# Ordering the two PSUM readers of the router logits bank and the next logits matmul in the MoE routing phase

A Trainium2 kernel in raw Bass, reviewed for correctness before it was run.

## The reference

~~~python
import numpy as np
import jax
import jax.numpy as jnp
def _softmax(x, axis=-1):
    return jax.nn.softmax(x, axis=axis)
def _gelu(x):
    return jax.nn.gelu(x, approximate=True)
def _silu(x):
    return jax.nn.silu(x)
def _sigmoid(x):
    return jax.nn.sigmoid(x)
def _layernorm(x, axis=-1, eps=1e-05):
    m = jnp.mean(x, axis=axis, keepdims=True)
    v = jnp.var(x, axis=axis, keepdims=True)
    return (x - m) / jnp.sqrt(v + eps)
def _scatter_add(tgt, idx, src, axis=0):
    return tgt.at[idx].add(src)
def _segment_sum(src, seg, n):
    return jax.ops.segment_sum(src, seg, n)
kernel_name = 'mk_hybrid_d1_jaxref_r8_6d8276'
def setup_inputs(seed: int=0):
    np.random.seed(seed)
    _w = jnp.asarray
    def _L0_attn_a_setup():
        import jax, jax.numpy as jnp
        import numpy as np
        B, T, C = (8, 128, 256)
        def wkv(time_decay, time_first, k, v):
            w = -jnp.exp(time_decay)
            u = time_first
            b, t, c = k.shape
            k_t = jnp.transpose(k, (1, 0, 2))
            v_t = jnp.transpose(v, (1, 0, 2))
            def step(carry, kv):
                p, q, o = carry
                kt, vt = kv
                no = jnp.maximum(o, u + kt)
                A = jnp.exp(o - no)
                Bc = jnp.exp(u + kt - no)
                y = (A * p + Bc * vt) / (A * q + Bc)
                no2 = jnp.maximum(w + o, kt)
                A2 = jnp.exp(w + o - no2)
                B2 = jnp.exp(kt - no2)
                return ((A2 * p + B2 * vt, A2 * q + B2, no2), y)
            init = (jnp.zeros((b, c), k.dtype), jnp.zeros((b, c), k.dtype), jnp.full((b, c), -1e+38, k.dtype))
            _, y = jax.lax.scan(step, init, (k_t, v_t))
            return jnp.transpose(y, (1, 0, 2))
        key = jax.random.key(seed)
        k1, k2, k3, k4, k5 = jax.random.split(key, 5)
        x = jax.random.normal(k1, (B, T, C), dtype=jnp.float32)
        W_rvk = jax.random.normal(k2, (3 * C, C), dtype=jnp.float32) / np.sqrt(C).astype(np.float32)
        W_out = jax.random.normal(k3, (C, C), dtype=jnp.float32) / np.sqrt(C).astype(np.float32)
        time_decay = jax.random.normal(k4, (C,), dtype=jnp.float32) * 0.1
        time_first = jax.random.normal(k5, (C,), dtype=jnp.float32) * 0.1
        return {'x': x, 'W_rvk': W_rvk, 'W_out': W_out, 'time_decay': time_decay, 'time_first': time_first}
    _L0_attn_a_in = _L0_attn_a_setup()
    def _L0_attn_b_setup():
        import jax, jax.numpy as jnp
        import numpy as np
        B, S, HID, QK, H = (2, 256, 256, 256, 16)
        DK, DV = (QK // H, HID // H)
        EPS = 1e-05
        key = jax.random.key(seed)
        ks = jax.random.split(key, 8)
        sd = 1.0 / np.sqrt(HID)
        inp = {'x': jax.random.normal(ks[0], (B, S, HID), jnp.float32), 'wq': jax.random.normal(ks[1], (HID, QK), jnp.float32) * sd, 'bq': jnp.zeros((QK,), jnp.float32), 'wk': jax.random.normal(ks[2], (HID, QK), jnp.float32) * sd, 'bk': jnp.zeros((QK,), jnp.float32), 'wv': jax.random.normal(ks[3], (HID, HID), jnp.float32) * sd, 'bv': jnp.zeros((HID,), jnp.float32), 'wg': jax.random.normal(ks[4], (HID, HID), jnp.float32) * sd, 'bg': jnp.zeros((HID,), jnp.float32), 'wo': jax.random.normal(ks[5], (HID, HID), jnp.float32) * sd, 'bo': jnp.zeros((HID,), jnp.float32), 'gn_w': jnp.ones((HID,), jnp.float32), 'gn_b': jnp.zeros((HID,), jnp.float32), 'gamma': 1.0 - jnp.exp(jnp.linspace(-np.log(32.0), -np.log(512.0), H)).astype(jnp.float32)}
        return inp
    _L0_attn_b_in = _L0_attn_b_setup()
    def _L0_ffn_setup():
        import jax, jax.numpy as jnp
        import numpy as np
        B, T, D = (2, 128, 256)
        E, F, K = (64, 64, 4)
        S, HS = (2, 64 * 4)
        key = jax.random.key(seed)
        ks = jax.random.split(key, 9)
        s = 0.02
        f32 = jnp.float32
        return {'x': jax.random.normal(ks[0], (B, T, D), f32), 'router_w': jax.random.normal(ks[1], (D, E), f32) * s, 'router_bias': jnp.zeros((E,), f32), 'wg': jax.random.normal(ks[2], (E, D, F), f32) * s, 'wu': jax.random.normal(ks[3], (E, D, F), f32) * s, 'wd': jax.random.normal(ks[4], (E, F, D), f32) * s, 'swg': jax.random.normal(ks[5], (S, D, HS), f32) * s, 'swu': jax.random.normal(ks[6], (S, D, HS), f32) * s, 'swd': jax.random.normal(ks[7], (S, HS, D), f32) * s}
    _L0_ffn_in = _L0_ffn_setup()
    _d = {'L0_attn_a_x': _L0_attn_a_in['x'], 'L0_attn_a_W_rvk': _L0_attn_a_in['W_rvk'], 'L0_attn_a_W_out': _L0_attn_a_in['W_out'], 'L0_attn_a_time_decay': _L0_attn_a_in['time_decay'], 'L0_attn_a_time_first': _L0_attn_a_in['time_first'], 'L0_attn_b_wq': _L0_attn_b_in['wq'], 'L0_attn_b_bq': _L0_attn_b_in['bq'], 'L0_attn_b_wk': _L0_attn_b_in['wk'], 'L0_attn_b_bk': _L0_attn_b_in['bk'], 'L0_attn_b_wv': _L0_attn_b_in['wv'], 'L0_attn_b_bv': _L0_attn_b_in['bv'], 'L0_attn_b_wg': _L0_attn_b_in['wg'], 'L0_attn_b_bg': _L0_attn_b_in['bg'], 'L0_attn_b_wo': _L0_attn_b_in['wo'], 'L0_attn_b_bo': _L0_attn_b_in['bo'], 'L0_attn_b_gn_w': _L0_attn_b_in['gn_w'], 'L0_attn_b_gn_b': _L0_attn_b_in['gn_b'], 'L0_attn_b_gamma': _L0_attn_b_in['gamma'], 'L0_ffn_router_w': _L0_ffn_in['router_w'], 'L0_ffn_router_bias': _L0_ffn_in['router_bias'], 'L0_ffn_wg': _L0_ffn_in['wg'], 'L0_ffn_wu': _L0_ffn_in['wu'], 'L0_ffn_wd': _L0_ffn_in['wd'], 'L0_ffn_swg': _L0_ffn_in['swg'], 'L0_ffn_swu': _L0_ffn_in['swu'], 'L0_ffn_swd': _L0_ffn_in['swd']}
    _x0 = _d['L0_attn_a_x']
    _d['L0_attn_a_x'] = jax.random.normal(jax.random.fold_in(jax.random.key(seed), 1), (4, 1024, 256), dtype=_x0.dtype)
    del _x0
    return _d
def reference(L0_attn_a_x, L0_attn_a_W_rvk, L0_attn_a_W_out, L0_attn_a_time_decay, L0_attn_a_time_first, L0_attn_b_wq, L0_attn_b_bq, L0_attn_b_wk, L0_attn_b_bk, L0_attn_b_wv, L0_attn_b_bv, L0_attn_b_wg, L0_attn_b_bg, L0_attn_b_wo, L0_attn_b_bo, L0_attn_b_gn_w, L0_attn_b_gn_b, L0_attn_b_gamma, L0_ffn_router_w, L0_ffn_router_bias, L0_ffn_wg, L0_ffn_wu, L0_ffn_wd, L0_ffn_swg, L0_ffn_swu, L0_ffn_swd):
    def _L0_attn_a_ref(x, W_rvk, W_out, time_decay, time_first):
        import jax, jax.numpy as jnp
        import numpy as np
        B, T, C = (8, 128, 256)
        def wkv(time_decay, time_first, k, v):
            w = -jnp.exp(time_decay)
            u = time_first
            b, t, c = k.shape
            k_t = jnp.transpose(k, (1, 0, 2))
            v_t = jnp.transpose(v, (1, 0, 2))
            def step(carry, kv):
                p, q, o = carry
                kt, vt = kv
                no = jnp.maximum(o, u + kt)
                A = jnp.exp(o - no)
                Bc = jnp.exp(u + kt - no)
                y = (A * p + Bc * vt) / (A * q + Bc)
                no2 = jnp.maximum(w + o, kt)
                A2 = jnp.exp(w + o - no2)
                B2 = jnp.exp(kt - no2)
                return ((A2 * p + B2 * vt, A2 * q + B2, no2), y)
            init = (jnp.zeros((b, c), k.dtype), jnp.zeros((b, c), k.dtype), jnp.full((b, c), -1e+38, k.dtype))
            _, y = jax.lax.scan(step, init, (k_t, v_t))
            return jnp.transpose(y, (1, 0, 2))
        rvk = jnp.einsum('btc,dc->btd', x, W_rvk)
        r, v, k = jnp.split(rvk, 3, axis=-1)
        y = jax.nn.sigmoid(r) * wkv(time_decay, time_first, k, v)
        return jnp.einsum('btc,dc->btd', y, W_out)
    def _L0_attn_b_ref(x, wq, bq, wk, bk, wv, bv, wg, bg, wo, bo, gn_w, gn_b, gamma):
        import jax, jax.numpy as jnp
        import numpy as np
        B, S, HID, QK, H = (2, 256, 256, 256, 16)
        DK, DV = (QK // H, HID // H)
        EPS = 1e-05
        b, s, hid = x.shape
        h = gamma.shape[0]
        dk = wq.shape[1] // h
        dv = hid // h
        q = (x @ wq + bq).reshape(b, s, h, dk).transpose(0, 2, 1, 3)
        k = (x @ wk + bk).reshape(b, s, h, dk).transpose(0, 2, 1, 3)
        v = (x @ wv + bv).reshape(b, s, h, dv).transpose(0, 2, 1, 3)
        idx = jnp.arange(s)
        diff = idx[:, None] - idx[None, :]
        expn = jnp.maximum(diff, 0).astype(x.dtype)
        dmask = jnp.where(diff >= 0, gamma[:, None, None] ** expn, 0.0)
        scores = jnp.einsum('bhnd,bhmd->bhnm', q, k) * dmask
        ret = jnp.einsum('bhnm,bhmv->bhnv', scores, v)
        mean = ret.mean(axis=(2, 3), keepdims=True)
        var = ((ret - mean) ** 2).mean(axis=(2, 3), keepdims=True)
        norm = (ret - mean) * jax.lax.rsqrt(var + EPS)
        norm = norm * gn_w.reshape(h, dv)[None, :, None, :] + gn_b.reshape(h, dv)[None, :, None, :]
        ro = norm.transpose(0, 2, 1, 3).reshape(b, s, hid)
        gate = jax.nn.silu(x @ wg + bg)
        out = gate * ro @ wo + bo
        return out
    def _L0_ffn_ref(x, router_w, router_bias, wg, wu, wd, swg, swu, swd):
        import jax, jax.numpy as jnp
        import numpy as np
        B, T, D = (2, 128, 256)
        E, F, K = (64, 64, 4)
        S, HS = (2, 64 * 4)
        b, t, d = x.shape
        flat = x.reshape(b * t, d)
        n = flat.shape[0]
        logits = flat @ router_w
        scores = jax.nn.softmax(logits, axis=-1)
        _, topk_idx = jax.lax.top_k(logits + router_bias, K)
        topk_scores = jnp.take_along_axis(scores, topk_idx, axis=-1)
        topk_scores = topk_scores / topk_scores.sum(axis=-1, keepdims=True)
        comb = jnp.zeros((n, E), dtype=flat.dtype).at[jnp.arange(n)[:, None], topk_idx].set(topk_scores)
        g = jax.nn.silu(jnp.einsum('nd,edf->nef', flat, wg))
        u = jnp.einsum('nd,edf->nef', flat, wu)
        routed = jnp.einsum('ne,nef,efd->nd', comb, g * u, wd)
        sg = jax.nn.silu(jnp.einsum('nd,sdh->nsh', flat, swg))
        su = jnp.einsum('nd,sdh->nsh', flat, swu)
        shared = jnp.einsum('nsh,shd->nd', sg * su, swd)
        return (routed + shared).reshape(b, t, d)
    x = L0_attn_a_x
    x = x + _L0_attn_a_ref(_layernorm(x, axis=-1), L0_attn_a_W_rvk, L0_attn_a_W_out, L0_attn_a_time_decay, L0_attn_a_time_first)
    x = x + _L0_ffn_ref(_layernorm(x, axis=-1), L0_ffn_router_w, L0_ffn_router_bias, L0_ffn_wg, L0_ffn_wu, L0_ffn_wd, L0_ffn_swg, L0_ffn_swu, L0_ffn_swd)
    x = x + _L0_attn_b_ref(_layernorm(x, axis=-1), L0_attn_b_wq, L0_attn_b_bq, L0_attn_b_wk, L0_attn_b_bk, L0_attn_b_wv, L0_attn_b_bv, L0_attn_b_wg, L0_attn_b_bg, L0_attn_b_wo, L0_attn_b_bo, L0_attn_b_gn_w, L0_attn_b_gn_b, L0_attn_b_gamma)
    x = x + _L0_ffn_ref(_layernorm(x, axis=-1), L0_ffn_router_w, L0_ffn_router_bias, L0_ffn_wg, L0_ffn_wu, L0_ffn_wd, L0_ffn_swg, L0_ffn_swu, L0_ffn_swd)
    return x
_drawn_inputs = setup_inputs
def setup_inputs(seed=0):
    import zlib
    import numpy as np
    out = dict(_drawn_inputs(seed))
    spreads = {'L0_attn_b_bq': (0.0, 0.1),
     'L0_attn_b_bk': (0.0, 0.1),
     'L0_attn_b_bv': (0.0, 0.1),
     'L0_attn_b_bg': (0.0, 0.1),
     'L0_attn_b_bo': (0.0, 0.1),
     'L0_attn_b_gn_w': (1.0, 0.2),
     'L0_attn_b_gn_b': (0.0, 0.1),
     'L0_ffn_router_bias': (0.0, 0.8)}
    factors = {'L0_attn_a_time_decay': 2.845,
     'L0_attn_a_time_first': 3.613,
     'L0_ffn_router_w': 8.0,
     'L0_ffn_wg': 8.0,
     'L0_ffn_wu': 8.0,
     'L0_ffn_wd': 8.0}
    for name, (base, spread) in spreads.items():
        noise = np.random.default_rng([zlib.crc32(name.encode()), seed]).standard_normal(out[name].shape)
        drawn = base * np.exp(spread * noise) if base else spread * noise
        out[name] = jnp.asarray(drawn.astype(out[name].dtype))
    for name, factor in factors.items():
        out[name] = (out[name] * factor).astype(out[name].dtype)
    return out
~~~

## The kernel before

This version failed with a data race:

~~~text
PsumBankConflict: PSUM bank conflict (core 0): Activation READ(moe1_lg) and the earlier DVE READ(moe1_lg) both use PSUM bank 2, partitions 0-31, and nothing orders them: the earlier instruction is DVE instruction #251 and engine Activation is only synchronized with DVE instructions through #250. Two engines may not access one 2048-byte PSUM bank within the same 32-partition quadrant at the same time, reads included and whether or not their bytes overlap (here partitions 0-127 on DVE and 0-127 on Activation): the bank is one single-ported RAM per partition and the hardware does not arbitrate. On trn2 the NEFF runs to completion and NRT reports TRAINIUM_NC_ERROR_TYPE_PSUM_COLLISION (NRT_EXEC_COMPLETED_WITH_ERR, code 1004), a colliding read can return corrupted data and a colliding Activation or DVE write is mostly dropped; measured for every pairing of a PE write, an Activation read or write and a DVE read or write in one block, clean across quadrants and across banks. Order the two with a semaphore wait, or put them on different banks. (neuron-cc's scheduler fences such pairs, in a pass concourse does not run; Tile serializes the accesses to each PSUM bank.)
Prior Instruction I-2904 : DVE TensorTensor wait:S[moe1_route_lg_full]>=1 out=[dt.float32@arena_set+9984:[[43008, 128], [1, 256]]] in=[dt.float32@moe1_lg_set:[[256, 128], [1, 256]], dt.float32@arena_set+34134:[[43008, 128], [1, 256]]] op=AluOpType.add  update:S[moe1_route_steps]++1
[cut]
~~~

Parts that the change does not touch are left out, as marked.

~~~python
from contextlib import ExitStack
import concourse.bass as bass
from concourse import mybir
P = 128
F32 = mybir.dt.float32
BF16 = mybir.dt.bfloat16
I32 = mybir.dt.int32
U32 = mybir.dt.uint32
ALU = mybir.AluOpType
ACT = mybir.ActivationFunctionType
AX_X = mybir.AxisListType.X
EPS = 1e-5
class Arena:
    def __init__(self, tensor, floats):
        self.tensor, self.floats, self.at = tensor, floats, 0
    def take(self, *shape, at=None):
        n = 1
        for s in shape:
            n *= s
        start = self.at if at is None else at
        assert start + n <= self.floats, (start, n, self.floats)
        if at is None:
# ... lines 23 to 31 left out
class Sems:
# ... lines 33 to 35 left out
    def __call__(self, name):
        if name not in self.known:
            self.known[name] = self.nc.alloc_semaphore(name=f"{self.phase}_{name}")
# ... lines 39 to 58 left out
def time_mix(nc, k, x, w_rvk, w_out, time_decay, time_first):
    B, T, C = x.shape
    TB = T // P
    CH = C // P
    N = 512
    BLK = N // P
    HALVES = B * T // N
    UNITS = HALVES * CH
    RING = 4
    R_MIN = 36.0
# ... lines 69 to 100 left out
    with ExitStack() as ctx:
        sem = Sems(nc, ctx, "mix")
        rkv = [[ctx.enter_context(nc.psum_tensor(f"mix_{g}{c}", [P, N], F32)) for g in "kvr"] for c in range(2)]
        banks = [ctx.enter_context(nc.psum_tensor(f"mix_{g}", [P, N], F32)) for g in ("tp", "op")]
# ... lines 105 to 239 left out
        def _(dve):
# ... lines 241 to 246 left out
            SETUP = 1 + 5 * CH
# ... lines 248 to 299 left out
                    tiles = k.res[:, BLK * g + 2 * j:BLK * g + 2 * j + 2, :]
                    dve.tensor_tensor(tiles, tiles, banks[j][:, :].rearrange("p (j c) -> p j c", c=C), ALU.add)\
                        .then_inc(sem("op_read"), 1)
            statistics(0)
            normalise(0)
            leads()
            statistics(1)
            normalise(1)
            statistics(2)
            differences(0)
            for n in range(UNITS + 3):
                if n + 1 < UNITS:
                    differences(n + 1)
                if n % 2 == 1 and (n + 5) // 2 < HALVES:
                    statistics((n + 5) // 2)
                if n % 2 == 0 and n // 2 + 2 < HALVES:
                    normalise(n // 2 + 2)
                if n < UNITS:
                    states(n)
                if n % 2 == 0 and n >= 4:
                    add_output((n - 4) // 2)
                if 2 <= n < UNITS + 2:
                    outputs(n - 2)
            dve.wait_ge(sem("op_read"), 2 * HALVES)
class Slots:
    NO_PAIR = 2.0
    TAIL = 4
    def __init__(self, nc, tokens, width, experts, choices):
        self.tiles = tokens * choices // P + experts
        self.pairs = tokens * choices
        self.width = width + self.TAIL
        self.x = nc.dram_tensor("slots_x", (self.tiles * P, self.width), F32, kind="Internal").ap()
        self.y = nc.dram_tensor("pairs_y", (self.pairs, width), F32, kind="Internal").ap()
        self.expert = nc.dram_tensor("slots_expert", (self.tiles,), I32, kind="Internal").ap()
class Choices:
    def __init__(self, k, sem, ring):
        self.k, self.sem, self.ring = k, sem, ring
        self.G, self.K = ring.shape[1], ring.shape[2]
        self.y = k.slots.y.rearrange("(t p i) d -> t p i d", p=P, i=self.K)
    def load(self, sp, t):
        if t >= self.G:
            sp.wait_ge(self.sem("added"), 2 * self.K * ((t - self.G) // 2 + 1))
        sp.dma_start(self.ring[:, t % self.G], self.y[t]).then_inc(self.sem(f"in{t % self.G}"), 16)
    def add_pair(self, dve, pair, turn, place):
        k = self.k
        for i in range(self.K):
            for j in range(2):
                if i == 0:
                    dve.wait_ge(self.sem(f"in{place + j}"), 16 * turn + 16)
                else:
                    dve.wait_ge(self.sem("added"), 2 * self.K * pair + 2 * i + j - 1)
                tile = one_tile(k.res, 2 * pair + j)
                weight = k.gate[:, bass.ds(2 * pair + j, 1), i:i + 1].rearrange("p o i -> p (o i)")
                dve.scalar_tensor_tensor(tile, self.ring[:, place + j, i, :], weight, tile, ALU.mult, ALU.add)\
                    .then_inc(self.sem("added"), 1)
    def settled(self, dve, pairs):
        dve.wait_ge(self.sem("added"), 2 * self.K * pairs)
def experts(nc, k, phase, zeroed, router_w, router_bias, w_gu, w_d, sw_gu, sw_d, out=None):
    NT, D = k.res.shape[1], k.res.shape[2]
    E = router_w.shape[1]
    F = w_d.shape[1]
    K = 4
    KH = D // P
    BLK = 4
    N = BLK * P
    NB = NT // BLK
    SH = sw_d.shape[0] // P
    NX = k.slots.tiles
    slots = k.slots
    arena = k.arena
    arena.at = 0
    W = slots.width
    ARING, BRING, TRING, LRING = 5, 3, 3, 3
    xa = arena.take(ARING * BLK, W)
    xb = arena.take(BRING * BLK, W)
    XB_AT = ARING * BLK * W
    XB_END = arena.at
    hot = [arena.take(BLK * K * E // 2).bitcast(BF16).rearrange("p (t e) -> p t e", e=E) for _ in range(LRING)]
    chosen = arena.take(BLK * E // 2).bitcast(BF16)
    biased = arena.take(BLK, E)
    logit = [arena.take(BLK, E) for _ in range(LRING)]
    place = arena.take(BLK, E)
    newer = arena.take(BLK, E)
    picked = arena.take(BLK * K, E)
    ends = arena.take(NB, E)
    sgu = arena.take(KH, 2 * SH * P)
    sd = arena.take(SH, D)
    assert arena.at <= E * D
    wd = arena.take(E, D, at=0)
    arena.at = E * D
    wgu = arena.take(KH, E, 2 * F)
    slot = arena.take(NT, K).bitcast(I32)
    pair = arena.take(NT, K).bitcast(I32)
    gate = k.gate
    expert_row = arena.take(NX).bitcast(I32)
    at_experts = arena.at
    count = arena.take(2, E)
    over = arena.take(E).bitcast(I32)
    rows = arena.take(2, E).bitcast(I32)
    fresh = arena.take(E)
    since = arena.take(E)
    shift = arena.take(E)
    place_of = arena.take(E)
    rows_of = arena.take(E)
    moved = arena.take(E)
    slot_f = arena.take(BLK * K)
    gate_max = arena.take(NT)
    gate_sum = arena.take(NT)
    tile_no = arena.take(2)
    tile_expert = arena.take(2)
    tile_expert_i = arena.take(2).bitcast(I32)
    rw = arena.take(KH, E)
    bias = arena.take(BLK, E)
    stats = arena.take(BLK, 6)
    moments = arena.take(2, BLK, 2)
    rstd = arena.take(2, BLK)
    offset = arena.take(2, BLK)
    best = arena.take(BLK, 8)
    which = arena.take(BLK, 8).bitcast(U32)
    choice = arena.take(BLK * K)
    xnt = arena.take(TRING, KH * N).rearrange("p r (h n) -> p r h n", n=N)
    sg = arena.take(2, N)
    sht = arena.take(2 * SH, N)
    arena.at = at_experts
    XRING, YRING = 8, 4
    xin = arena.take(XRING, 2, W)
    goes_to = arena.take(XRING, 2).bitcast(I32)
    xt = arena.take(2, 2 * KH * P)
    weights = arena.take(2, 2, KH, 2 * F)
    sig = arena.take(2, 2 * P)
    ht = arena.take(2, 2 * P)
    ytile = arena.take(YRING, 2, D)
    arena.at = at_experts
    G = 8
    chosen_y = arena.take(G, K, D)
    AHEAD = 2
    LANDED = 16 * BLK * K // 2
    with ExitStack() as ctx:
        sem = Sems(nc, ctx, phase + "_route")
        tp = ctx.enter_context(nc.psum_tensor(f"{phase}_tp", [P, N], F32))
        down_ps = ctx.enter_context(nc.psum_tensor(f"{phase}_down", [P, 2, D], F32))
        lg = ctx.enter_context(nc.psum_tensor(f"{phase}_lg", [P, BLK, E], F32))
        ranks = ctx.enter_context(nc.psum_tensor(f"{phase}_ranks", [P, 2 * BLK, E], F32))
        gate_ps = [ctx.enter_context(nc.psum_tensor(f"{phase}_gate{i}", [P, N], F32)) for i in range(2)]
        up_ps = [ctx.enter_context(nc.psum_tensor(f"{phase}_up{i}", [P, N], F32)) for i in range(2)]
        block = ctx.enter_context(nc.Block())
        def tiles_of(ring, n, depth):
            return ring[:, BLK * (n % depth):BLK * (n % depth + 1)]
        @block.sync
        def _(sp):
            sp.dma_start(rw, router_w.rearrange("(h p) n -> p h n", p=P)).then_inc(sem("rw"), 16)
            for j in range(BLK):
                sp.dma_start(bias[:, j, :], router_bias.rearrange("(o e) -> o e", o=1).to_broadcast([P, E]))\
                    .then_inc(sem("rw"), 16)
            sp.dma_start(sgu, sw_gu.rearrange("(h p) n -> p h n", p=P)).then_inc(sem("shared_w"), 16)
            sp.dma_start(sd, sw_d.rearrange("(j p) n -> p j n", p=P)).then_inc(sem("shared_w"), 16)
            sp.dma_start(wgu, w_gu.rearrange("(h p) e n -> p h e n", p=P)).then_inc(sem("wgu"), 16)
            def load_down(first, end):
                sp.dma_start(wd[0:F, first:end], w_d[first:end].rearrange("e f d -> f e d")).then_inc(sem("wd"), 16)
            def from_float(at):
                return -(-at // D)
            BW = BLK * W
            assert NB == 8 and ARING == 5 and BRING == 3
            sp.wait_ge(sem("landed_a"), LANDED * (NB - 3))
            load_down(from_float(3 * BW), XB_AT // D)
            sp.wait_ge(sem("tile_expert"), 1)
            sp.dma_start(slots.expert.rearrange("(p j) -> p j", j=2), tile_expert_i[0:NX // 2])\
                .then_inc(sem("expert_out"), 16)
            sp.wait_ge(sem("expert_out"), 16)
            sp.dma_start(expert_row[0:1], slots.expert.rearrange("(o n) -> o n", o=1)).then_inc(sem("expert_in"), 16)
            sp.wait_ge(sem("landed_a"), LANDED * (NB - 2))
            load_down(0, BW // D)
            sp.wait_ge(sem("landed_b"), LANDED * (NB - 2))
            sp.wait_ge(sem("picks_done"), NB)
            sp.wait_ge(sem("down_full"), 2 * NB)
            load_down(from_float(XB_AT + 2 * BW), E)
            sp.wait_ge(sem("landed_a"), LANDED * (NB - 1))
            load_down(BW // D, 2 * BW // D)
            sp.wait_ge(sem("landed_b"), LANDED * (NB - 1))
            load_down(XB_AT // D, (XB_AT + BW) // D)
            sp.wait_ge(sem("landed_a"), LANDED * NB)
            load_down(2 * BW // D, from_float(3 * BW))
            sp.wait_ge(sem("landed_b"), LANDED * NB)
            load_down((XB_AT + BW) // D, from_float(XB_AT + 2 * BW))
            sp.wait_ge(sem("expert_in"), 16)
            sp.wait_ge(sem("wgu"), 16)
            sp.wait_ge(sem("wd"), 7 * 16)
        @block.tensor
        def _(pe):
            def transposes(n, h):
                pe.wait_ge(sem("xn_done"), BLK * (n + 1))
                if n or h:
                    pe.wait_ge(sem("tp_read"), KH * n + h)
                for j in range(BLK):
                    last = pe.transpose(tp[:, j * P:(j + 1) * P], tiles_of(xa, n, ARING)[:, j, h * P:(h + 1) * P],
                                        k.ident[:, :])
                last.then_inc(sem("tp_full"), 1)
            def logits(n):
                pe.wait_ge(sem("tp_read"), KH * (n + 1))
                if n:
                    pe.wait_ge(sem("lg_biased"), n)
                    pe.wait_ge(sem("lg_copied"), n)
                for j in range(BLK):
                    for h in range(KH):
                        last = pe.matmul(lg[:, j, :], xnt[:, n % TRING, h, j * P:(j + 1) * P], rw[:, h, :],
                                         start=h == 0, stop=h == KH - 1)
                last.then_inc(sem("lg_full"), 1)
            def rank(n):
                pe.wait_ge(sem("chosen_ready"), n + 1)
                if n:
                    pe.wait_ge(sem("ranks_read"), n)
                pe.matmul(ranks[:, 0:BLK, :], k.tri_bf[:, :], chosen[:, :], start=True, stop=False, skip_group_check=True)
                for back in range(1, BLK):
                    pe.matmul(ranks[:, back:BLK, :], k.ones_bf[:, :], chosen[:, 0:(BLK - back) * E],
                              start=False, stop=back == BLK - 1, skip_group_check=True)
                for j in range(BLK):
                    last = pe.matmul(ranks[:, BLK, :], k.ones_bf[:, :], chosen[:, j * E:(j + 1) * E],
                                     start=j == 0, stop=j == BLK - 1, skip_group_check=True)
                last.then_inc(sem("ranked"), 1)
            def gate_up(n, j):
                q = SH * n + j
                pe.wait_ge(sem("tp_read"), KH * (n + 1))
                if q >= 2:
                    pe.wait_ge(sem("sht_ready"), q - 1)
                for bank, at in ((gate_ps[q % 2], j * P), (up_ps[q % 2], (SH + j) * P)):
                    for h in range(KH):
                        last = pe.matmul(bank[:, :], sgu[:, h, at:at + P], xnt[:, n % TRING, h, :],
                                         start=h == 0, stop=h == KH - 1)
                last.then_inc(sem("gu_full"), 1)
            def down(n, half):
                pe.wait_ge(sem("sht_ready"), SH * (n + 1))
                if n or half:
                    pe.wait_ge(sem("down_read"), 2 * n + half)
                for i in range(2):
                    at = (2 * half + i) * P
                    for m in range(SH):
                        last = pe.matmul(down_ps[:, i, :], sht[:, SH * (n % 2) + m, at:at + P], sd[:, m, :],
                                         start=m == 0, stop=m == SH - 1)
                last.then_inc(sem("down_full"), 1)
            def ahead(n):
                for h in range(KH):
                    transposes(n, h)
                logits(n)
            pe.wait_ge(k.const_ready, k.CONSTS)
            transposes(0, 0)
            transposes(0, 1)
            pe.wait_ge(sem("rw"), 16 * (1 + BLK))
            logits(0)
            transposes(1, 0)
            rank(0)
            transposes(1, 1)
            logits(1)
            transposes(2, 0)
            transposes(2, 1)
            pe.wait_ge(sem("shared_w"), 32)
            gate_up(0, 0)
            gate_up(0, 1)
            rank(1)
            logits(2)
            for n in range(NB):
                gate_up(n, 2)
                gate_up(n, 3)
                if n + 3 < NB:
                    transposes(n + 3, 0)
                if n + AHEAD < NB:
                    rank(n + AHEAD)
                down(n, 0)
                if n + 1 < NB:
                    gate_up(n + 1, 0)
                    gate_up(n + 1, 1)
                if n + 3 < NB:
                    transposes(n + 3, 1)
                    logits(n + 3)
                down(n, 1)
        @block.scalar
        def _(act):
            act.preload_act_table(ACT.Silu)
            def normalise(n):
                act.wait_ge(sem("moments_ready"), n + 1)
                if n >= ARING:
                    act.wait_ge(sem("landed_a"), LANDED * (n - ARING + 1))
                for j in range(BLK):
                    act.activation(tiles_of(xa, n, ARING)[:, j, 0:D], k.res[:, BLK * n + j, :], ACT.Identity,
                                   bias=offset[:, n % 2, j:j + 1], scale=rstd[:, n % 2, j:j + 1])\
                        .then_inc(sem("xn_done"), 1)
            def second(n):
                act.wait_ge(sem("xn_done"), BLK * (n + 1))
                if n >= BRING:
                    act.wait_ge(sem("landed_b"), LANDED * (n - BRING + 1))
                act.activation(tiles_of(xb, n, BRING)[:, :, 0:D], tiles_of(xa, n, ARING)[:, :, 0:D], ACT.Copy)\
                    .then_inc(sem("xb_done"), 1)
            def keep_transposes(n, h):
                act.wait_ge(sem("tp_full"), KH * n + h + 1)
                if n >= TRING:
                    act.wait_ge(sem("gu_full"), SH * (n - TRING + 1))
                    act.wait_ge(sem("lg_full"), n - TRING + 1)
                act.activation(xnt[:, n % TRING, h, :], tp[:, :], ACT.Copy).then_inc(sem("tp_read"), 1)
            def keep_logits(n):
                act.wait_ge(sem("lg_full"), n + 1)
                if n >= LRING:
                    act.wait_ge(sem("picks_done"), n - LRING + 1)
                act.activation(logit[n % LRING], lg[:, :, :], ACT.Copy).then_inc(sem("lg_copied"), 1)
            def silu(n, j):
                q = SH * n + j
                act.wait_ge(sem("gu_full"), q + 1)
                if q >= 2:
                    act.wait_ge(sem("sht_ready"), q - 1)
                act.activation(sg[:, q % 2, :], gate_ps[q % 2][:, :], ACT.Silu).then_inc(sem("sg_ready"), 1)
            normalise(0)
            keep_transposes(0, 0)
            keep_transposes(0, 1)
            normalise(1)
            keep_logits(0)
            second(0)
            keep_transposes(1, 0)
            keep_transposes(1, 1)
            normalise(2)
            keep_logits(1)
            second(1)
            keep_transposes(2, 0)
            keep_transposes(2, 1)
            normalise(3)
            silu(0, 0)
            silu(0, 1)
            keep_logits(2)
            for n in range(NB):
                silu(n, 2)
                silu(n, 3)
                if n + 3 < NB:
                    keep_transposes(n + 3, 0)
                if n + 1 < NB:
                    silu(n + 1, 0)
                    silu(n + 1, 1)
                if n + 3 < NB:
                    keep_transposes(n + 3, 1)
                    keep_logits(n + 3)
                if n + 4 < NB:
                    normalise(n + 4)
                if n + AHEAD < NB:
                    second(n + AHEAD)
            act.preload_act_table(ACT.Exp)
            act.wait_ge(sem("gates_shifted"), 1)
            act.activation(gate, gate, ACT.Exp).then_inc(sem("gate_exps"), 1)
        @block.gpsimd
        def _(pool):
            pool.iota(pair, [[K * P, NT], [1, K]], base=0, channel_multiplier=K).then_inc(sem("made"), 1)
            pool.iota(tile_no[0:NX // 2], [[P, 2]], base=0, channel_multiplier=2 * P,
                      allow_small_or_imprecise_dtypes=True).then_inc(sem("made"), 1)
            pool.memset(xa[:, :, D + 1:W], 0.0).then_inc(sem("made"), 1)
            pool.memset(xb[:, :, D + 1:W], 0.0).then_inc(sem("made"), 1)
            pool.wait_ge(sem("made"), 4)
            pool.sem_inc(sem("tables"), 1)
            rows_by = ((xa, ARING, "landed_a", "numbered_a"), (xb, BRING, "landed_b", "numbered_b"))
            powers = Chain(pool, sem("power_steps"))
            def power(n):
                pool.wait_ge(sem("var_ready"), n + 1)
                powers.link(pool.tensor_tensor(rstd[:, n % 2], rstd[:, n % 2], k.minus_half[:, 0:BLK], ALU.pow))
                pool.tensor_tensor(offset[:, n % 2], offset[:, n % 2], rstd[:, n % 2], ALU.mult)\
                    .then_inc(sem("moments_ready"), 1)
            def number(n, i):
                ring, depth, landed, numbered = rows_by[i % 2]
                if i >= 2:
                    pool.wait_ge(sem(landed), LANDED * n + LANDED // 2)
                elif n >= depth:
                    pool.wait_ge(sem(landed), LANDED * (n - depth + 1))
                pool.tensor_copy(tiles_of(ring, n, depth)[:, :, D:D + 1].bitcast(I32),
                                 pair[:, BLK * n:BLK * (n + 1), i:i + 1]).then_inc(sem(numbered), 1)
            def scatter(n, i):
                ring, depth, landed, numbered = rows_by[i % 2]
                pool.wait_ge(sem(numbered), 2 * n + i // 2 + 1)
                for j in range(BLK):
                    pool.indirect_dma_start(out=slots.x, in_=tiles_of(ring, n, depth)[:, j, :], in_offset=None,
                                            out_offset=bass.IndirectOffsetOnAxis(
                                                ap=slot[:, BLK * n + j, i:i + 1], axis=0)).then_inc(sem(landed), 16)
            for n in range(3):
                power(n)
            pool.wait_ge(k.slots_zeroed, zeroed)
            for n in range(NB):
                number(n, 0)
                number(n, 1)
                pool.wait_ge(sem("xn_done"), BLK * (n + 1))
                pool.wait_ge(sem("slots_ready"), n + 1)
                scatter(n, 0)
                pool.wait_ge(sem("xb_done"), n + 1)
                scatter(n, 1)
                number(n, 2)
                scatter(n, 2)
                number(n, 3)
                scatter(n, 3)
                if n + 3 < NB:
                    power(n + 3)
            pool.wait_ge(sem("landed_a"), LANDED * NB)
            pool.wait_ge(sem("landed_b"), LANDED * NB)
        @block.vector
        def _(dve):
            steps = Chain(dve, sem("steps"))
            def statistics(n):
                place_ = n % 2
                if n >= 2:
                    dve.wait_ge(sem("xn_done"), BLK * (n - 1))
                    dve.wait_ge(sem("moments_ready"), n - 1)
                for j in range(BLK):
                    steps.step(dve.bn_stats(stats[:, j, :], k.res[:, BLK * n + j, :]))
                steps.settled()
                for j in range(BLK):
                    steps.step(dve.bn_aggr(moments[:, place_, j], stats[:, j, :]))
                steps.settled()
                steps.step(dve.tensor_scalar(rstd[:, place_], moments[:, place_, :, 1], EPS, None, ALU.add))
                steps.link(dve.tensor_scalar(offset[:, place_], moments[:, place_, :, 0], -1.0, None, ALU.mult))
                dve.sem_inc(sem("var_ready"), 1)
            def choose(n):
                hots = hot[n % LRING]
                by_choice = hots.rearrange("p (t i) e -> p t i e", i=K)
                sums = chosen.rearrange("p (t e) -> p t e", e=E)
                dve.wait_ge(sem("lg_full"), n + 1)
                steps.link(dve.tensor_tensor(biased, lg[:, :, :], bias, ALU.add))
                dve.sem_inc(sem("lg_biased"), 1)
                for j in range(BLK):
                    steps.step(dve.max(best[:, j, :], biased[:, j, :]))
                steps.settled()
                for j in range(BLK):
                    steps.step(dve.max_index(which[:, j, :], best[:, j, :], biased[:, j, :]))
                steps.settled()
                steps.link(dve.tensor_copy(choice.rearrange("p (t i) -> p t i", i=K), which[:, :, 0:K]))
                steps.link(dve.tensor_tensor(hots, k.iota64[:, 0:E].unsqueeze(1).to_broadcast([P, BLK * K, E]),
                                             choice.unsqueeze(2).to_broadcast([P, BLK * K, E]), ALU.is_equal))
                steps.link(dve.tensor_tensor(sums, by_choice[:, :, 0, :], by_choice[:, :, 1, :], ALU.add))
                for i in range(2, K):
                    steps.link(dve.tensor_tensor(sums, sums, by_choice[:, :, i, :], ALU.add))
                dve.sem_inc(sem("chosen_ready"), 1)
            def slots_of(n):
                now, old = n % 2, (n + 1) % 2
                dve.wait_ge(sem("ranked"), n + 1)
                over_tiles = [P, BLK, E]
                if n == 0:
                    steps.step(dve.tensor_copy(place, ranks[:, 0:BLK, :]))
                    steps.link(dve.tensor_copy(count[:, now], ranks[:, BLK, :]))
                else:
                    steps.step(dve.tensor_tensor(place, ranks[:, 0:BLK, :], place_of.unsqueeze(1).to_broadcast(over_tiles),
                                                 ALU.add))
                    steps.link(dve.tensor_tensor(count[:, now], ranks[:, BLK, :], count[:, old], ALU.add))
                dve.sem_inc(sem("ranks_read"), 1)
                steps.link(dve.tensor_scalar(over, count[:, now], float(P - 1), None, ALU.add))
                steps.link(dve.tensor_scalar(rows[:, now], over, -P, None, ALU.bitwise_and))
                if n == 0:
                    steps.link(dve.tensor_tensor_scan(ends[:, n], k.ones_f[:, 0:E], rows[:, now], 0.0, ALU.mult, ALU.add))
                    steps.link(dve.tensor_tensor(shift, ends[:, n], rows[:, now], ALU.subtract))
                    steps.link(dve.tensor_tensor(place, place, shift.unsqueeze(1).to_broadcast(over_tiles), ALU.add))
                else:
                    steps.link(dve.tensor_tensor(fresh, rows[:, now], rows[:, old], ALU.subtract))
                    steps.link(dve.tensor_tensor_scan(ends[:, n], k.ones_f[:, 0:E], fresh, ends[:, n - 1, E - 1:E],
                                                      ALU.mult, ALU.add))
                    steps.step(dve.tensor_tensor(newer, place, rows_of.unsqueeze(1).to_broadcast(over_tiles), ALU.is_ge))
                    steps.link(dve.tensor_tensor(since, ends[:, n], rows[:, now], ALU.subtract))
                    steps.link(dve.tensor_tensor(moved, since, shift, ALU.subtract))
                    steps.link(dve.tensor_tensor(newer, newer, moved.unsqueeze(1).to_broadcast(over_tiles), ALU.mult))
                    steps.link(dve.tensor_tensor(place, place, newer, ALU.add))
                by_choice = hot[n % LRING].rearrange("p (t i) e -> p t i e", i=K)
                steps.link(dve.tensor_tensor(picked.rearrange("p (t i) e -> p t i e", i=K), by_choice,
                                             place.unsqueeze(2).to_broadcast([P, BLK, K, E]), ALU.mult))
                steps.link(dve.tensor_reduce(slot_f, picked, AX_X, ALU.add))
                steps.link(dve.tensor_copy(slot[:, BLK * n:BLK * (n + 1), :].rearrange("p t i -> p (t i)"), slot_f))
                dve.sem_inc(sem("slots_ready"), 1)
                if n:
                    steps.link(dve.scalar_tensor_tensor(moved, fresh, 0.0, moved, ALU.is_gt, ALU.mult))
                    steps.link(dve.tensor_tensor(shift, shift, moved, ALU.add))
                steps.step(dve.tensor_tensor(place_of, count[:, now], shift, ALU.add))
                steps.link(dve.tensor_tensor(rows_of, rows[:, now], shift, ALU.add))
            def pick_gates(n):
                by_choice = hot[n % LRING].rearrange("p (t i) e -> p t i e", i=K)
                dve.wait_ge(sem("lg_copied"), n + 1)
                steps.link(dve.tensor_tensor(picked.rearrange("p (t i) e -> p t i e", i=K), by_choice,
                                             logit[n % LRING].unsqueeze(2).to_broadcast([P, BLK, K, E]), ALU.mult))
                steps.link(dve.tensor_reduce(gate[:, BLK * n:BLK * (n + 1), :].rearrange("p t i -> p (t i)"), picked,
                                             AX_X, ALU.add))
                dve.sem_inc(sem("picks_done"), 1)
            def multiply(n, j):
                q = SH * n + j
                dve.wait_ge(sem("sg_ready"), q + 1)
                if n >= 2:
                    dve.wait_ge(sem("down_full"), 2 * (n - 1))
                dve.tensor_tensor(sht[:, SH * (n % 2) + j, :], sg[:, q % 2, :], up_ps[q % 2][:, :], ALU.mult)\
                    .then_inc(sem("sht_ready"), 1)
            def add_down(n, half):
                dve.wait_ge(sem("down_full"), 2 * n + half + 1)
                tiles = k.res[:, BLK * n + 2 * half:BLK * n + 2 * half + 2, :]
                dve.tensor_tensor(tiles, tiles, down_ps[:, :, :], ALU.add).then_inc(sem("down_read"), 1)
            def name_pages():
                HALF = NX // 2
                passed = picked.rearrange("p t e -> p (t e)")[0:HALF, 0:NB * E]
                every_end = ends.rearrange("p n e -> p (n e)")
                dve.wait_ge(sem("tables"), 1)
                for j in range(2):
                    steps.link(dve.tensor_scalar(passed, every_end[0:HALF], tile_no[0:HALF, j:j + 1], None, ALU.is_le))
                    steps.link(dve.tensor_reduce(tile_expert[0:HALF, j:j + 1], passed, AX_X, ALU.add))
                steps.link(dve.tensor_copy(tile_expert_i[0:HALF], tile_expert[0:HALF]))
                steps.link(dve.tensor_scalar(tile_expert_i[0:HALF], tile_expert_i[0:HALF], E - 1, None, ALU.bitwise_and))
                dve.sem_inc(sem("tile_expert"), 1)
            statistics(0)
# ... lines 799 to 830 left out
    with ExitStack() as ctx:
        sem = Sems(nc, ctx, phase + "_exp")
        xt_ps, h_ps, y_ps = [[ctx.enter_context(nc.psum_tensor(f"{phase}_{g}{i}", [P, 512], F32))
                              for i in range(2)] for g in ("ext", "eh", "ey")]
        x_v = slots.x.rearrange("(s t p) d -> s p t d", p=P, t=2)
        NP = NX // 2
        RING = XRING
        LAG = 3
# ... lines 839 to 985 left out
    with ExitStack() as ctx:
# ... lines 987 to 995 left out
        def _(sp):
            OUTS = NT // G
# ... lines 998 to 1005 left out
def retention(nc, k, w_qk, w_vg, w_o, b_q, b_k, b_vg, b_o, gn_w, gn_b, gamma, batches):
    B = batches
    NT, D = k.res.shape[1], k.res.shape[2]
    TB = NT // B
    HEADS = gamma.shape[0]
    DH = D // HEADS
    CH = D // P
    HC = HEADS // CH
    GR = 4
    BLK = 4
    N = BLK * P
    T = TB * P
    H = TB // BLK
    COUNT = float(T * DH)
# ... lines 1020 to 1059 left out
    G = 4
    chosen_y = arena.take(G, k.gate.shape[2], D)
    powers_dram = nc.dram_tensor("gamma_powers", (HEADS, 2 * P + 1), F32, kind="Internal").ap()
    with ExitStack() as ctx:
        sem = Sems(nc, ctx, "ret")
        choices = Choices(k, sem, chosen_y)
        def bank(name):
            return ctx.enter_context(nc.psum_tensor(f"ret_{name}", [P, N], F32))
# ... lines 1068 to 1074 left out
        LOADS = 12
        TP_TURN = TB + H
# ... lines 1077 to 1080 left out
        UP_TURN = TB - 1
        PJ_T = 3 * CH
        PJ_USES = PJ_T + BLK // 2
# ... lines 1084 to 1089 left out
        RT_TURN = TB + 2 + TB // 2
        block = ctx.enter_context(nc.Block())
        @block.sync
        def _(sp):
# ... lines 1094 to 1116 left out
            W = 2 * P + 1
# ... lines 1118 to 1515 left out
class Kept:
    CONSTS = 7
    def __init__(self, nc, ctx):
        def sb(name, shape, dt):
            return ctx.enter_context(nc.sbuf_tensor(name, shape, dt))
# ... lines 1521 to 1529 left out
        self.const_made = ctx.enter_context(nc.semaphore("const_made"))
        self.const_ready = ctx.enter_context(nc.semaphore("const_ready"))
# ... lines 1532 to 1534 left out
        self.slots_zeroed = ctx.enter_context(nc.semaphore("slots_zeroed"))
# ... lines 1536 to 1569 left out
def kernel(**inputs):
# ... lines 1571 to 1575 left out
    D = g[a + "x"].shape[-1]
# ... lines 1577 to 1603 left out
    aps = {n: nc.dram_tensor(n, v.shape, mybir.dt.from_np(v.dtype), kind="ExternalInput").ap()
           for n, v in arrays.items()}
    out = nc.dram_tensor("out", arrays["x"].shape, F32, kind="ExternalOutput").ap()
# ... lines 1607 to 1609 left out
~~~

## The change

The router logits bank `lg` has two readers. VectorE adds the bias in `choose`, and ScalarE copies the raw logits into the `logit` ring in `keep_logits`. The change puts the readers in a fixed order, with the ScalarE copy waiting for `lg_biased`, which VectorE raises once its add has finished. TensorE then needs only `lg_copied` before it refills the bank, because that count implies both reads are over.

~~~diff
--- before.py
+++ after.py
@@ -496,9 +496,8 @@
                 last.then_inc(sem("tp_full"), 1)
             def logits(n):
                 pe.wait_ge(sem("tp_read"), KH * (n + 1))
                 if n:
-                    pe.wait_ge(sem("lg_biased"), n)
                     pe.wait_ge(sem("lg_copied"), n)
                 for j in range(BLK):
                     for h in range(KH):
                         last = pe.matmul(lg[:, j, :], xnt[:, n % TRING, h, j * P:(j + 1) * P], rw[:, h, :],
@@ -594,9 +593,9 @@
                     act.wait_ge(sem("gu_full"), SH * (n - TRING + 1))
                     act.wait_ge(sem("lg_full"), n - TRING + 1)
                 act.activation(xnt[:, n % TRING, h, :], tp[:, :], ACT.Copy).then_inc(sem("tp_read"), 1)
             def keep_logits(n):
-                act.wait_ge(sem("lg_full"), n + 1)
+                act.wait_ge(sem("lg_biased"), n + 1)
                 if n >= LRING:
                     act.wait_ge(sem("picks_done"), n - LRING + 1)
                 act.activation(logit[n % LRING], lg[:, :, :], ACT.Copy).then_inc(sem("lg_copied"), 1)
             def silu(n, j):
~~~

## The check

The check is the build for the chip, then a run in the instruction-level simulator with its race detector on. The run must end, and the outputs must be finite and agree with the reference within bounds. The ways it can end:

A. it passes
B. a data race: two accesses to the same memory (SBUF, PSUM or DRAM) that nothing orders, a PSUM bank conflict among them
C. a semaphore race: a wait that different increments can meet, or an increment or clear that is not ordered with a wait and can change what the wait sees
D. deadlock or hang: instructions wait on each other for ever, whether the build finds the cycle, the simulator stops, or the run times out
E. NaN or inf turns up in an output or on the way
F. wrong values: finite, but they differ from the reference by more than the check allows
G. a read of memory that was never written or still holds another tile's data, or an access out of bounds
H. the build refuses the kernel: no space, an operand or instruction that the hardware rules do not allow, or a check of the builder such as low-precision accumulation
I. the chip stops the program with an error

## The review, before the run

**Bank `lg`, the reported conflict.** PE writes it in `logits(n)`, DVE reads it in `choose(n)`, and ACT reads it in `keep_logits(n)`. The Trainium skill's PSUM page says two engines may not use one bank and quadrant together, reads included, so both readers need an order.

- DVE starts after `dve.wait_ge(sem("lg_full"), n + 1)`.
- The add goes through `steps.link(...)`. The body of `Chain` is not shown, but its uses elsewhere need `link` to wait for completion. For example, Pool reads `rstd` straight after `powers.link`.
- `dve.sem_inc(sem("lg_biased"), 1)` therefore fires after the read has ended, not merely after issue.
- ACT now waits for `lg_biased >= n + 1`. The direct `lg_full` wait is gone but is implied through DVE.

**Refill of `lg`.** `logits(n)` keeps `pe.wait_ge(sem("lg_copied"), n)`. The n-th copy cannot start before `lg_biased >= n`, so the DVE read of trip n-1 is covered transitively. `gate_up` already relies on such a chain: it waits on `sht_ready` from DVE to protect `gate_ps`, which ACT reads.

**Counts.** NB = 8. `lg_full`, `lg_biased` and `lg_copied` each gain one per trip and end at 8. The largest ACT wait on `lg_biased` is 8, and the largest PE wait on `lg_copied` is 7. Each has a single incrementing engine, so no semaphore race appears.

**Ring `logit`, depth 3.** `keep_logits(n)` waits for `picks_done >= n - 2`, so `pick_gates(n-3)` has read the slot. `pick_gates(n)` waits for `lg_copied >= n + 1`. Safe.

**Deadlock, the main doubt.** ACT is in order and now stops at `keep_logits(n)` until DVE reaches `choose(n)`. The DVE call order after `statistics(0)` is not shown, so it has to be bounded from what is.

- n = 0: ACT has issued `normalise(0)` and `normalise(1)` by then. DVE `statistics(2)` and `statistics(3)` need only those. `statistics(4)` needs `normalise(2)`, which already lay behind `rank(0)` and hence behind `choose(0)`. No new cycle.
- n = 1: DVE must not put `multiply(0, 0)` or `statistics(5)` before `choose(1)`. PE issues `logits(1)` well before `gate_up(0, 0)`, so the natural order is right.
- n = 2: ACT stands before `silu(0, 2)`, so `choose(2)` must precede `multiply(0, 2)`.
- Loop: `keep_logits(n + 3)` stands before `silu(n + 1, 2)`, so `choose(n + 3)` must precede `multiply(n + 1, 2)`. PE issues `logits(n + 3)` before `gate_up(n + 1, 2)`, and `rank(n + 3)` follows `gate_up(n + 1, 3)`. Choosing early keeps PE from stalling. An order of `multiply(n, 2)`, `multiply(n, 3)`, `choose(n + 2)` would have been legal before and would now hang.

**Other banks.** `tp` is guarded by `tp_read`, `ranks` by `ranks_read`, `down_ps` by `down_read`, and `gate_ps`/`up_ps` by `sht_ready`. No other bank of this routing block has both an ACT and a DVE reader.

**Reuse by `wd`.** The load over `hot`, `logit`, `picked`, `ends` and `sgu` waits for `tile_expert`, `picks_done >= 8`, `down_full >= 16` and `landed_b`. The arena sums to 16128 floats below `E * D` = 16384. `biased` falls at 9984 and `bias` at 34134, matching the tool's message.

**Accumulation.** In `logits` the groups in the bank follow one another, so a later `start` clears bits that are no longer needed. In `rank` the count group starts after the rank group ends.

**Numerics.** No value changes. The picked raw logits, shifted and exponentiated, give the normalised top-4 softmax weights.

**Build.** Only waits change, with no new tensor or operand.

Least trust: the unseen position of `choose` against `multiply(·, 2)` on DVE. Next comes code after the old failure point, which the old run never reached.

Chances: A 0.67, B 0.09, C 0.02, D 0.14, E 0.01, F 0.04, G 0.01, H 0.01, I 0.01.

Forecast: A.

## The result

The version failed with a semaphore race.

~~~text
SemaphoreRace: Pool (I-2684) increments semaphore 106:moe1_route_landed_a from 640 to 656 and is not ordered after SP (I-1461)'s wait for it >= 640, which can be met by Pool (I-2646) (incremented it to 592), Pool (I-2649) (incremented it to 608), Pool (I-2652) (incremented it to 624), Pool (I-2655) (incremented it to 640) and also by Pool (I-2649) (incremented it to 608), Pool (I-2652) (incremented it to 624), Pool (I-2655) (incremented it to 640) and this update: on hardware the wait may pass after either.
~~~

## The repair

A later version passed the same check. Against the failing version:

~~~diff
--- before.py
+++ after.py
@@ -437,55 +437,58 @@
     with ExitStack() as ctx:
         sem = Sems(nc, ctx, phase + "_route")
         tp = ctx.enter_context(nc.psum_tensor(f"{phase}_tp", [P, N], F32))
         down_ps = ctx.enter_context(nc.psum_tensor(f"{phase}_down", [P, 2, D], F32))
         lg = ctx.enter_context(nc.psum_tensor(f"{phase}_lg", [P, BLK, E], F32))
         ranks = ctx.enter_context(nc.psum_tensor(f"{phase}_ranks", [P, 2 * BLK, E], F32))
         gate_ps = [ctx.enter_context(nc.psum_tensor(f"{phase}_gate{i}", [P, N], F32)) for i in range(2)]
         up_ps = [ctx.enter_context(nc.psum_tensor(f"{phase}_up{i}", [P, N], F32)) for i in range(2)]
         block = ctx.enter_context(nc.Block())
+        def landed(engine, ring, depth, n):
+            engine.wait_ge(sem(f"landed_{ring}{n % depth}"), LANDED * (n // depth + 1))
         def tiles_of(ring, n, depth):
             return ring[:, BLK * (n % depth):BLK * (n % depth + 1)]
         @block.sync
         def _(sp):
             sp.dma_start(rw, router_w.rearrange("(h p) n -> p h n", p=P)).then_inc(sem("rw"), 16)
             for j in range(BLK):
                 sp.dma_start(bias[:, j, :], router_bias.rearrange("(o e) -> o e", o=1).to_broadcast([P, E]))\
                     .then_inc(sem("rw"), 16)
             sp.dma_start(sgu, sw_gu.rearrange("(h p) n -> p h n", p=P)).then_inc(sem("shared_w"), 16)
             sp.dma_start(sd, sw_d.rearrange("(j p) n -> p j n", p=P)).then_inc(sem("shared_w"), 16)
             sp.dma_start(wgu, w_gu.rearrange("(h p) e n -> p h e n", p=P)).then_inc(sem("wgu"), 16)
             def load_down(first, end):
                 sp.dma_start(wd[0:F, first:end], w_d[first:end].rearrange("e f d -> f e d")).then_inc(sem("wd"), 16)
             def from_float(at):
                 return -(-at // D)
             BW = BLK * W
             assert NB == 8 and ARING == 5 and BRING == 3
-            sp.wait_ge(sem("landed_a"), LANDED * (NB - 3))
+            landed(sp, "a", ARING, NB - 5)
+            landed(sp, "a", ARING, NB - 4)
             load_down(from_float(3 * BW), XB_AT // D)
             sp.wait_ge(sem("tile_expert"), 1)
             sp.dma_start(slots.expert.rearrange("(p j) -> p j", j=2), tile_expert_i[0:NX // 2])\
                 .then_inc(sem("expert_out"), 16)
             sp.wait_ge(sem("expert_out"), 16)
             sp.dma_start(expert_row[0:1], slots.expert.rearrange("(o n) -> o n", o=1)).then_inc(sem("expert_in"), 16)
-            sp.wait_ge(sem("landed_a"), LANDED * (NB - 2))
+            landed(sp, "a", ARING, NB - 3)
             load_down(0, BW // D)
-            sp.wait_ge(sem("landed_b"), LANDED * (NB - 2))
+            landed(sp, "b", BRING, NB - 3)
             sp.wait_ge(sem("picks_done"), NB)
             sp.wait_ge(sem("down_full"), 2 * NB)
             load_down(from_float(XB_AT + 2 * BW), E)
-            sp.wait_ge(sem("landed_a"), LANDED * (NB - 1))
+            landed(sp, "a", ARING, NB - 2)
             load_down(BW // D, 2 * BW // D)
-            sp.wait_ge(sem("landed_b"), LANDED * (NB - 1))
+            landed(sp, "b", BRING, NB - 2)
             load_down(XB_AT // D, (XB_AT + BW) // D)
-            sp.wait_ge(sem("landed_a"), LANDED * NB)
+            landed(sp, "a", ARING, NB - 1)
             load_down(2 * BW // D, from_float(3 * BW))
-            sp.wait_ge(sem("landed_b"), LANDED * NB)
+            landed(sp, "b", BRING, NB - 1)
             load_down((XB_AT + BW) // D, from_float(XB_AT + 2 * BW))
             sp.wait_ge(sem("expert_in"), 16)
             sp.wait_ge(sem("wgu"), 16)
             sp.wait_ge(sem("wd"), 7 * 16)
         @block.tensor
         def _(pe):
             def transposes(n, h):
                 pe.wait_ge(sem("xn_done"), BLK * (n + 1))
                 if n or h:
@@ -570,27 +573,27 @@
                     transposes(n + 3, 1)
                     logits(n + 3)
                 down(n, 1)
         @block.scalar
         def _(act):
             act.preload_act_table(ACT.Silu)
             def normalise(n):
                 act.wait_ge(sem("moments_ready"), n + 1)
                 if n >= ARING:
-                    act.wait_ge(sem("landed_a"), LANDED * (n - ARING + 1))
+                    landed(act, "a", ARING, n - ARING)
                 for j in range(BLK):
                     act.activation(tiles_of(xa, n, ARING)[:, j, 0:D], k.res[:, BLK * n + j, :], ACT.Identity,
                                    bias=offset[:, n % 2, j:j + 1], scale=rstd[:, n % 2, j:j + 1])\
                         .then_inc(sem("xn_done"), 1)
             def second(n):
                 act.wait_ge(sem("xn_done"), BLK * (n + 1))
                 if n >= BRING:
-                    act.wait_ge(sem("landed_b"), LANDED * (n - BRING + 1))
+                    landed(act, "b", BRING, n - BRING)
                 act.activation(tiles_of(xb, n, BRING)[:, :, 0:D], tiles_of(xa, n, ARING)[:, :, 0:D], ACT.Copy)\
                     .then_inc(sem("xb_done"), 1)
             def keep_transposes(n, h):
                 act.wait_ge(sem("tp_full"), KH * n + h + 1)
                 if n >= TRING:
                     act.wait_ge(sem("gu_full"), SH * (n - TRING + 1))
                     act.wait_ge(sem("lg_full"), n - TRING + 1)
                 act.activation(xnt[:, n % TRING, h, :], tp[:, :], ACT.Copy).then_inc(sem("tp_read"), 1)
             def keep_logits(n):
@@ -642,59 +645,62 @@
         @block.gpsimd
         def _(pool):
             pool.iota(pair, [[K * P, NT], [1, K]], base=0, channel_multiplier=K).then_inc(sem("made"), 1)
             pool.iota(tile_no[0:NX // 2], [[P, 2]], base=0, channel_multiplier=2 * P,
                       allow_small_or_imprecise_dtypes=True).then_inc(sem("made"), 1)
             pool.memset(xa[:, :, D + 1:W], 0.0).then_inc(sem("made"), 1)
             pool.memset(xb[:, :, D + 1:W], 0.0).then_inc(sem("made"), 1)
             pool.wait_ge(sem("made"), 4)
             pool.sem_inc(sem("tables"), 1)
-            rows_by = ((xa, ARING, "landed_a", "numbered_a"), (xb, BRING, "landed_b", "numbered_b"))
+            rows_by = ((xa, ARING, "a"), (xb, BRING, "b"))
             powers = Chain(pool, sem("power_steps"))
             def power(n):
                 pool.wait_ge(sem("var_ready"), n + 1)
                 powers.link(pool.tensor_tensor(rstd[:, n % 2], rstd[:, n % 2], k.minus_half[:, 0:BLK], ALU.pow))
                 pool.tensor_tensor(offset[:, n % 2], offset[:, n % 2], rstd[:, n % 2], ALU.mult)\
                     .then_inc(sem("moments_ready"), 1)
             def number(n, i):
-                ring, depth, landed, numbered = rows_by[i % 2]
+                ring, depth, name = rows_by[i % 2]
                 if i >= 2:
-                    pool.wait_ge(sem(landed), LANDED * n + LANDED // 2)
+                    pool.wait_ge(sem(f"landed_{name}{n % depth}"), LANDED * (n // depth) + LANDED // 2)
                 elif n >= depth:
-                    pool.wait_ge(sem(landed), LANDED * (n - depth + 1))
+                    landed(pool, name, depth, n - depth)
                 pool.tensor_copy(tiles_of(ring, n, depth)[:, :, D:D + 1].bitcast(I32),
-                                 pair[:, BLK * n:BLK * (n + 1), i:i + 1]).then_inc(sem(numbered), 1)
+                                 pair[:, BLK * n:BLK * (n + 1), i:i + 1]).then_inc(sem(f"numbered_{name}"), 1)
             def scatter(n, i):
-                ring, depth, landed, numbered = rows_by[i % 2]
-                pool.wait_ge(sem(numbered), 2 * n + i // 2 + 1)
+                ring, depth, name = rows_by[i % 2]
+                pool.wait_ge(sem(f"numbered_{name}"), 2 * n + i // 2 + 1)
                 for j in range(BLK):
                     pool.indirect_dma_start(out=slots.x, in_=tiles_of(ring, n, depth)[:, j, :], in_offset=None,
                                             out_offset=bass.IndirectOffsetOnAxis(
-                                                ap=slot[:, BLK * n + j, i:i + 1], axis=0)).then_inc(sem(landed), 16)
+                                                ap=slot[:, BLK * n + j, i:i + 1], axis=0))\
+                        .then_inc(sem(f"landed_{name}{n % depth}"), 16)
             for n in range(3):
                 power(n)
             pool.wait_ge(k.slots_zeroed, zeroed)
             for n in range(NB):
                 number(n, 0)
                 number(n, 1)
                 pool.wait_ge(sem("xn_done"), BLK * (n + 1))
                 pool.wait_ge(sem("slots_ready"), n + 1)
                 scatter(n, 0)
                 pool.wait_ge(sem("xb_done"), n + 1)
                 scatter(n, 1)
                 number(n, 2)
                 scatter(n, 2)
                 number(n, 3)
                 scatter(n, 3)
                 if n + 3 < NB:
                     power(n + 3)
-            pool.wait_ge(sem("landed_a"), LANDED * NB)
-            pool.wait_ge(sem("landed_b"), LANDED * NB)
+            for n in range(NB - ARING, NB):
+                landed(pool, "a", ARING, n)
+            for n in range(NB - BRING, NB):
+                landed(pool, "b", BRING, n)
         @block.vector
         def _(dve):
             steps = Chain(dve, sem("steps"))
             def statistics(n):
                 place_ = n % 2
                 if n >= 2:
                     dve.wait_ge(sem("xn_done"), BLK * (n - 1))
                     dve.wait_ge(sem("moments_ready"), n - 1)
                 for j in range(BLK):
~~~

## Which parts matter

Each of these was run through the same check:

- only the part of the repair at lines 446 to 446 (from `def tiles_of(ring, n, depth):`) of the failing version: failed with a semaphore race, as before
- the repair without its part at lines 463 to 472 (from `sp.wait_ge(sem("landed_a"), LANDED * (NB - 3))`) of the failing version: deadlocked ("DeadlockException: Deadlock detected! / simulate(): machine quiescent with 5 timeline(s) still parked — deadlock: /   core 0 I-1461: parked on SemWait { wait: SyncWait { sync_type: semaphore, id: 106, ant_name: Some("moe1_route_landed_a"), wait_mode: sem_ge_imm, wait_value: Some(640), wait_reg: None }, receive_overhead_ns: 0 }")
- the repair without its part at lines 476 to 579 (from `sp.wait_ge(sem("landed_a"), LANDED * (NB - 1))`) of the failing version: deadlocked ("DeadlockException: Deadlock detected! / simulate(): machine quiescent with 9 timeline(s) still parked — deadlock: /   core 0 I-1461: parked on SemWait { wait: SyncWait { sync_type: semaphore, id: 106, ant_name: Some("moe1_route_landed_a3"), wait_mode: sem_ge_imm, wait_value: Some(128), wait_reg: None }, receive_overhead_ns: 0 }")
- the repair without its part at lines 587 to 587 (from `act.wait_ge(sem("landed_b"), LANDED * (n - BRING + 1))`) of the failing version: deadlocked ("DeadlockException: Deadlock detected! / simulate(): machine quiescent with 6 timeline(s) still parked — deadlock: /   core 0 I-1461: parked on SemWait { wait: SyncWait { sync_type: semaphore, id: 106, ant_name: Some("moe1_route_landed_a3"), wait_mode: sem_ge_imm, wait_value: Some(128), wait_reg: None }, receive_overhead_ns: 0 }")
- the repair without its part at lines 672 to 691 (from `ap=slot[:, BLK * n + j, i:i + 1], axis=0)).then_inc(sem(landed), 16)`) of the failing version: deadlocked ("DeadlockException: Deadlock detected! / simulate(): machine quiescent with 32 timeline(s) still parked — deadlock: /   core 0 I-1461: parked on SemWait { wait: SyncWait { sync_type: semaphore, id: 106, ant_name: Some("moe1_route_landed_a3"), wait_mode: sem_ge_imm, wait_value: Some(128), wait_reg: None }, receive_overhead_ns: 0 }")

## Why

The fault is in how the scatter DMAs signal completion. Every scatter from ring `xa` adds 16 to one running semaphore, `.then_inc(sem(landed), 16)`, while waiters ask for intermediate totals such as `sp.wait_ge(sem("landed_a"), LANDED * (NB - 3))`. Several of those DMAs can be in flight together, so such a total need not say which of them have landed.

**Arithmetic.** LANDED is 16 · 4 · 4 / 2 = 128. A trip n of Pool's loop issues four DMAs in `scatter(n, 0)` and four in `scatter(n, 2)` on `landed_a`, which makes 128 per trip. SP's wait is for 128 · 5 = 640 and is meant to say that blocks 0 to 4 have landed.

The four increments to 592, 608, 624 and 640 are the 37th to 40th, so they belong to `scatter(4, 2)`. The step from 640 to 656 is the 41st, the first DMA of `scatter(5, 0)`.

**Missing order.** After issuing `scatter(4, 2)`, Pool waits on `landed_a` only in `number(5, 0)`, for LANDED * (5 - 5 + 1) = 128, which was met long before. Its other waits up to `scatter(5, 0)` concern `landed_b`, `numbered_a`, `numbered_b`, `var_ready`, the `power_steps` chain, `xn_done` and `slots_ready`. None needs `scatter(4, 2)` to have landed. Three of its DMAs plus the first of block 5 also make 640, which is the alternative the message lists, without I-2646.

**Other places, by the same count (not run).**
- SP's waits for 768 and 896 on either semaphore can be filled by `scatter(6, ...)` and `scatter(7, ...)`.
- ACT's `second(7)` waits for `landed_b` at 640. ACT knows only 576, through `power(7)`, and `scatter(5, 1)` may already be issued.
- The waits in `normalise` are covered. `normalise(5)` needs `power(5)`, which follows `number(2, 2)` and its wait for 320, the whole total issued by then.
- The final waits for 1024 are exact totals.

**Repair.** It gives each ring slot its own semaphore, `landed_{name}{n % depth}`, and waits for `LANDED * (n // depth + 1)`. A slot's semaphore is next raised by block n + depth. That scatter follows `xn_done` or `xb_done`, and hence the ACT instruction that waited for block n.

Each SP wait now asks for the final total of its semaphore: 128 on a3 and a4, 256 on a0, a1, a2 and b2, 384 on b0 and b1. No later increment exists to fill it. This removes the ambiguity itself, so it is a cure and does not merely silence the check.

**Parts.** Adding only the helper leaves the race, because nothing calls it. Each of the four runs without one part deadlocked. The old and new names then disagree: in the first, SP waits on `landed_a`, which no scatter raises any more. These runs show that the pieces must go together. They do not show separately which of the other waits raced.

**Unrelated.** The change to `logits` and `keep_logits` does not touch these semaphores. The PSUM conflict on `lg` was not reported again, and the passing version leaves those lines alone. The `landed_a` lines were already in the earlier version, whose run stopped at the PSUM conflict. Whether it would have raised this message next was not run.

## On a chip

It could do harm: the Trainium skill's DMA page reports waits on a semaphore shared by two in-flight DMAs passing early on trn2, with stale data read. By the code, SP's `load_down(from_float(3 * BW), XB_AT // D)` could then overwrite most of `xa` slots 3 and 4 on partitions 0 to 63 while a block 4 scatter still reads slot 4, putting expert weights into `slots_x` rows. No run shows how often the timing would allow it.

## The review in hindsight

The review gave C 0.02 and never counted `landed_a` or `landed_b`. Under **Reuse by `wd`** it wrote that the load "waits for `tile_expert`, `picks_done >= 8`, `down_full >= 16` and `landed_b`". The presence of a wait was taken as proof that the ring was free. It looked at one load only and did not ask which increments could meet the value.

Its semaphore check, "Each has a single incrementing engine, so no semaphore race appears", covered only `lg_full`, `lg_biased` and `lg_copied`. The test also does not carry over to DMA semaphores: Pool alone issues every increment of `landed_a`, yet those DMAs finish independently.

The code showed it before any run. `LANDED * (NB - 3)` is 640, eight DMAs per trip make 640 after trip 4, and the next trip's `number(5, 0)` waits only for 128. So `scatter(5, 0)` can add to the count while `scatter(4, 2)` is in flight.

The analysis of the `lg` bank held: the conflict was not reported again and the passing version keeps the change. Naming "code after the old failure point" as a risk was right, but it was ranked second and not followed into the shared DMA counters.

## What to carry to other kernels

For every wait on a DMA semaphore, list the increments that can be in flight when it is tested. For an intermediate total, check whether a later increment can stand in for a missing one: look for an order that puts the next increment after the wait, or for an earlier wait that already covers the value. Where neither is found, consider a semaphore per ring slot, as in the passing version, and check in the same way that a slot's next increment follows the waits for its last use. One issuing engine is no protection, since its DMAs finish independently. When a change clears the first reported race, recount the semaphores of the code beyond that point, which the earlier run never judged.
